# A change to a kernel

A Trainium2 kernel in raw Bass. Each change is traced through the code before it is run; then its result is given, and at the end why.

## The inputs

From the reference program:

~~~python
kernel_name = 'mk_seq_postln_d1_jaxref_r2_6e38d6'
~~~

The reference program's inputs, by name, type and shape:

~~~text
L0_attn_hidden_states: float32 [2, 4096, 512]
L0_attn_in_proj_w: float32 [2048, 512]
L0_attn_conv_w: float32 [1024, 1, 4]
L0_attn_conv_b: float32 [1024]
L0_attn_x_proj_w: float32 [96, 1024]
L0_attn_dt_proj_w: float32 [1024, 64]
L0_attn_dt_proj_b: float32 [1024]
L0_attn_A_log: float32 [1024, 16]
L0_attn_D: float32 [1024]
L0_attn_out_proj_w: float32 [512, 1024]
L0_ffn_W1: float32 [2048, 512]
L0_ffn_b1: float32 [2048]
L0_ffn_W2: float32 [512, 2048]
L0_ffn_b2: float32 [512]
~~~

## The kernel

This version passes the check below.

~~~python
from contextlib import ExitStack
import concourse.bass as bass
from concourse import mybir
F32 = mybir.dt.float32
F32R = mybir.dt.float32r
ALU = mybir.AluOpType
ACT = mybir.ActivationFunctionType
AX = mybir.AxisListType
P = 128
BATCH, SEQ, DM = 2, 4096, 512
DI, NS, KC, DTR = 1024, 16, 4, 64
DFF = 2048
TC = 512
CHUNKS = BATCH * SEQ // TC
CPB = SEQ // TC
NB = DI // P
KM = DM // P
TB = TC // P
HB = NB // 2
XD = DTR + 2 * NS
NJ = DFF // P
EPS_LN = 1e-5
EPS_Q = 1e-5
ONE_UP = 1.0 + 2.0 ** -23
STEPS = 2 * NS
class Chunk:
    def __init__(self, i, j, bases=None):
        self.i, self.j, self.par, self.bases = i, j, j % 2, bases
    def count(self, per_chunk, count):
        base = self.bases[per_chunk] if self.bases else self.i * (2 * per_chunk)
        return base + (self.j * per_chunk + count)
    def token(self):
        return self.i * TC + (self.par * SEQ + self.j // 2 * TC)
    def near(self, d):
        return Chunk(self.i, self.j + d, self.bases)
def wait(eng, sem, chunk, per_chunk, count):
    value = chunk.count(per_chunk, count)
    if not isinstance(value, int) or value > 0:
        eng.wait_ge(sem, value)
def walk(eng, body):
    body(Chunk(0, 0), True, False)
    with eng.Fori(0, CHUNKS // 2 - 1) as i:
        bases = {n: eng.snap(i * (2 * n)) for n in (1, 4, 8, 16, 32, 64, 128)}
        for j in (1, 2):
            body(Chunk(i, j, bases), False, False)
    body(Chunk(CHUNKS // 2 - 1, 1), False, True)
KINDS = {"x": NB, "z": NB, "xd": 1, "ct": 1, "dt": NB, "y": NB, "o": TB}
CONV_STEP = 16
SLOTS = {}
for _tb in range(TB):
    for _s in range(8):
        SLOTS[_s, _tb] = [("x", _s, (_tb,))]
    for _s in range(8, 16):
        SLOTS[_s, _tb] = [("o", (_s - 8) // 2, (_s % 2 * TB + _tb,))]
SLOTS[CONV_STEP, 1] = [("z", 0, tuple(range(KM))), ("z", 1, tuple(range(KM))), ("xd", 0, tuple(range(NB)))]
SLOTS[17, 0] = [("ct", 0, ())]
DT_AT = {17: (0,), 18: (1, 2), 19: (3, 4), 20: (5, 6), 21: (7,)}
for _s, _tiles in DT_AT.items():
    for _n, _i in enumerate(_tiles):
        SLOTS.setdefault((_s, _n), []).append(("dt", _i, ()))
Z_AT = {18: 2, 20: 3, 22: 4, 24: 5, 26: 6, 27: 7}
for _s, _i in Z_AT.items():
    if _s in DT_AT:
        SLOTS[_s, 2], SLOTS[_s, 3] = [("z", _i, (0, 1))], [("z", _i, (2, 3))]
    else:
        for _tb in range(TB):
            SLOTS[_s, _tb] = [("z", _i, (_tb,))]
LN_STEP = 23
Z_SILU_STEP = STEPS - 1
SP_STEP = {19 + 2 * q: q for q in range(4)}
CONV_DONE = [(i // 2) * 2 * KC + 2 * (KC - 1) + i % 2 + 1 for i in range(NB)]
RESIDUAL_STEP = {10 + 2 * tb: tb for tb in range(TB)}
def banks():
    order = [("y", i) for i in range(NB)]
    for s in range(STEPS):
        for tb in range(TB):
            for kind, i, _ in SLOTS.get((s, tb), []):
                if (kind, i) not in order:
                    order.append((kind, i))
    return {name: n % 2 for n, name in enumerate(order)}
BANK = banks()
def mixer_phase(nc, x_tm, x_cm, w_in, conv_w, conv_b, w_xp, w_dt, b_dt, a_log, d_skip, w_out, b_rows, x1):
    ctx = ExitStack()
    with ctx:
        def sb(name, shape, dt=F32):
            return ctx.enter_context(nc.sbuf_tensor(name, shape, dt))
        def sem(name):
            return ctx.enter_context(nc.semaphore(name))
        win = sb("win", [P, 2, KM, P])
        wout = sb("wout", [P, NB, DM])
        wxp = sb("wxp", [P, NB, XD])
        wdt = sb("wdt", [DTR, DI])
        ident = sb("ident", [P, P])
        cw = sb("cw", [P, NB, KC])
        cb = sb("cb", [P, NB])
        bdt = sb("bdt", [P, NB])
        dsk = sb("dsk", [P, NB])
        aneg = sb("aneg", [P, NB, NS])
        minus1 = sb("minus1", [P, 1])
        ones = sb("ones_hb", [P, HB])
        epsln = sb("epsln", [P, 1])
        xt = sb("xt", [P, KM, TC])
        xres = sb("xres", [P, TB, DM])
        xpad = sb("xpad", [P, NB, KC - 1 + TC])
        hist = sb("hist", [P, 2, NB, KC - 1])
        x = sb("x", [P, 2, NB, TC])
        z = sb("z", [P, NB, TC])
        dt = sb("dt", [P, 2, NB, TC])
        dtx = sb("dtx", [P, NB, TC])
        yt = sb("yt", [P, TB, DI])
        bb = sb("bb", [P, 2, TC])
        dbu = sb("dbu", [P, 2, 2, TC])
        h = sb("h", [P, 2, HB, TC])
        carry = sb("carry", [P, 2, NS, NB])
        xdbl = sb("xdbl", [XD, TC])
        ct = sb("ct", [P, 2, TB, XD])
        stats = sb("stats", [P, TB, 6])
        mv = sb("mv", [P, TB, 2])
        lnv = sb("lnv", [P, TB])
        rstd = sb("rstd", [P, TB])
        def quarter(q):
            return slice(2 * q, 2 * q + 2)
        def t2(q):
            return xpad[:, 2 * (q % 2):2 * (q % 2) + 2, KC - 1:]
        def t3(q):
            return xpad[:, HB + 2 * (q % 2):HB + 2 * (q % 2) + 2, KC - 1:]
        G = [ctx.enter_context(nc.psum_tensor(f"gemm{i}", [P, 512], F32)) for i in range(2)]
        DA = [ctx.enter_context(nc.psum_tensor(f"decay{i}", [P, TC], F32)) for i in range(4)]
        HT = [ctx.enter_context(nc.psum_tensor(f"ht{i}", [P, 512], F32)) for i in range(2)]
        weights_in = sem("weights_in")
        alog_in = sem("alog_in")
        win_in = {kind: [sem(f"win_{kind}{i}") for i in range(2)] for kind in "xz"}
        xt_in = {kind: sem(f"xt_{kind}_in") for kind in "xz"}
        x_in = sem("x_in")
        b_out = sem("b_out")
        bb_in = [sem("bb_in0"), sem("bb_in1")]
        x1_out = sem("x1_out")
        consts_set = sem("consts_set")
        ident_zero = sem("ident_zero")
        ident_set = sem("ident_set")
        a_exp = sem("a_exp")
        a_set = sem("a_set")
        full = {kind: sem(f"{kind}_full") for kind in KINDS}
        read = {kind: sem(f"{kind}_read") for kind in KINDS}
        state_zero = sem("state_zero")
        hist_put = sem("hist_put")
        hist_saved = sem("hist_saved")
        conv_step = sem("conv_step")
        x_ready = sem("x_ready")
        z_ready = sem("z_ready")
        abs_ready = sem("abs_ready")
        e_ready = sem("e_ready")
        u_ready = sem("u_ready")
        l1_ready = sem("l1_ready")
        l23_ready = sem("l23_ready")
        s1_ready = sem("s1_ready")
        abs2_ready = sem("abs2_ready")
        s_ready = sem("s_ready")
        log1p_ready = sem("log1p_ready")
        dt_ready = sem("dt_ready")
        dtx_ready = sem("dtx_ready")
        decay_ready = sem("decay_ready")
        dbu_ready = sem("dbu_ready")
        scanned = sem("scanned")
        carried = sem("carried")
        ht_full = sem("ht_full")
        y_added = sem("y_added")
        gated = sem("gated")
        stats_ready = sem("stats_ready")
        stats_seen = sem("stats_seen")
        mv_ready = sem("mv_ready")
        lnv_ready = sem("lnv_ready")
        rstd_ready = sem("rstd_ready")
        x1_ready = sem("x1_ready")
        N_WEIGHTS = 7
        SCANS = NS * NB
        DBUS = NS * HB
        ADDS = STEPS * TB
        def wait_full(eng, kind, chunk, i):
            wait(eng, full[kind], chunk, KINDS[kind], i + 1)
        def wait_read(eng, kind, chunk, i):
            wait(eng, read[kind], chunk, KINDS[kind], i + 1)
        block = ctx.enter_context(nc.Block())
        @block.sync
        def _(sp):
            def load_xt(token, kind):
                sp.dma_start(xt[:, :, :], x_cm.rearrange("(k p) t -> p k t", p=P)[:, :, bass.ds(token, TC)])\
                    .then_inc(xt_in[kind], 16)
            def load_win(kind, i):
                block_of = i + (NB if kind == "z" else 0)
                sp.dma_start(win[:, i % 2, :, :], w_in[block_of]).then_inc(win_in[kind][i % 2], 16)
            def load_bb(c, n):
                wait(sp, dbu_ready, c, DBUS, (n - 1) * HB)
                sp.dma_start(bb[:, n % 2, :], b_rows[c.par, n:n + 1, :].to_broadcast([P, TC])).then_inc(bb_in[n % 2], 16)
            def store_b(f):
                wait_read(sp, "xd", f, 0)
                sp.dma_start(b_rows[f.par, :, :], xdbl[DTR:DTR + NS, :]).then_inc(b_out, 16)
            def store_x1(p, token):
                wait(sp, x1_ready, p, 1, 1)
                sp.dma_start(x1[bass.ds(token, TC), :].rearrange("(a p) e -> p a e", p=P), xres[:, :, :])\
                    .then_inc(x1_out, 16)
            def load_x(p, token):
                wait(sp, x1_out, p, 16, 0)
                sp.dma_start(xres[:, :, :], x_tm[bass.ds(token, TC), :].rearrange("(a p) e -> p a e", p=P))\
                    .then_inc(x_in, 16)
            first = Chunk(0, 0)
            load_xt(0, "x")
            load_win("x", 0)
            load_win("x", 1)
            sp.dma_start(cw[:, :, :], conv_w).then_inc(weights_in, 16)
            for dst, src in ((cb, conv_b), (bdt, b_dt), (dsk, d_skip)):
                sp.dma_start(dst[:, :], src).then_inc(weights_in, 16)
            sp.dma_start(aneg[:, :, :], a_log).then_inc(alog_in, 16)
            sp.dma_start(wxp[:, :, :], w_xp.rearrange("(i p) e -> p i e", p=P)).then_inc(weights_in, 16)
            sp.dma_start(wdt[:, :], w_dt).then_inc(weights_in, 16)
            sp.dma_start(wout[:, :, :], w_out.rearrange("(i p) e -> p i e", p=P)).then_inc(weights_in, 16)
            for i in range(2, NB):
                wait_full(sp, "x", first, i - 2)
                load_win("x", i)
            store_b(first)
            def chunk(c, is_first, is_last):
                p, f = c.near(-1), c.near(1)
                fixed = isinstance(c.i, int)
                tok_c, tok_f, tok_p = (t if fixed else sp.snap(t) for t in (c.token(), f.token(), p.token()))
                if not is_last:
                    if is_first:
                        wait_full(sp, "x", c, NB - 1)
                    else:
                        wait_full(sp, "z", p, NB - 1)
                    load_xt(tok_f, "x")
                    load_win("x", 0)
                    load_win("x", 1)
                wait(sp, b_out, c, 16, 16)
                load_bb(c, 0)
                load_bb(c, 1)
                if not is_first:
                    load_x(p, tok_p)
                if not is_last:
                    for i in range(2, NB):
                        wait_full(sp, "x", f, i - 2)
                        load_win("x", i)
                        if i % 2 == 0:
                            load_bb(c, i // 2 + 1)
                    wait_full(sp, "x", f, NB - 1)
                else:
                    for n in range(2, 5):
                        load_bb(c, n)
                    wait_full(sp, "z", p, NB - 1)
                load_xt(tok_c, "z")
                load_win("z", 0)
                load_win("z", 1)
                for n in range(5, 10):
                    load_bb(c, n)
                for i in (2, 3):
                    wait_full(sp, "z", c, i - 2)
                    load_win("z", i)
                if not is_last:
                    store_b(f)
                for i, n in ((4, 10), (5, 11), (6, 12), (7, 13)):
                    load_bb(c, n)
                    wait_full(sp, "z", c, i - 2)
                    load_win("z", i)
                load_bb(c, 14)
                load_bb(c, 15)
                if not is_first:
                    store_x1(p, tok_p)
            walk(sp, chunk)
            last = Chunk(CHUNKS // 2 - 1, 1)
            load_x(last, last.token())
            store_x1(last, last.token())
            wait(sp, x1_out, last, 16, 16)
        @block.gpsimd
        def _(pool):
            nc.gpsimd.memset(ones[:, :], 1.0).then_inc(consts_set, 1)
            nc.gpsimd.memset(minus1[:, :], -1.0).then_inc(consts_set, 1)
            nc.gpsimd.memset(epsln[:, :], EPS_LN).then_inc(consts_set, 1)
            nc.gpsimd.memset(ident[:, :], 0.0).then_inc(ident_zero, 1)
            pool.wait_ge(consts_set, 3)
            pool.wait_ge(ident_zero, 1)
            nc.gpsimd.affine_select(out=ident[:, :], in_=ident[:, :], compare_op=ALU.not_equal, fill=1.0,
                                    base=0, pattern=[[-1, P]], channel_multiplier=1).then_inc(ident_set, 1)
            def gate(p, i):
                if i == 0:
                    wait(pool, z_ready, p, NB, NB)
                wait_read(pool, "y", p, i)
                nc.gpsimd.tensor_tensor(x[:, p.par, i, :], x[:, p.par, i, :], z[:, i, :], ALU.mult).then_inc(gated, 1)
            def save_state(c, s):
                n, hf = s // 2, s % 2
                wait(pool, scanned, c, SCANS, (s + 1) * HB)
                last = h[:, hf, :, TC - 1]
                nc.gpsimd.tensor_tensor(carry[:, c.par, n, hf * HB:(hf + 1) * HB], last, ones[:, :], ALU.mult)\
                    .then_inc(carried, 1)
            def chunk(c, is_first, is_last):
                for s in range(STEPS):
                    n, hf = s // 2, s % 2
                    if s >= 2:
                        save_state(c, s - 2)
                    elif not is_first:
                        save_state(c.near(-1), STEPS - 2 + s)
                    if hf == 0:
                        wait(pool, bb_in[n % 2], c, NS // 2 * 16, (n // 2 + 1) * 16)
                    for q in (2 * hf, 2 * hf + 1):
                        m = n * HB + q
                        if n == 0:
                            wait(pool, dtx_ready, c, 4, q + 1)
                        wait(pool, scanned, c, SCANS, 2 * (m - 1))
                        nc.gpsimd.tensor_tensor(dbu[:, m % 2, :, :], dtx[:, quarter(q), :],
                                                bb[:, n % 2:n % 2 + 1, :].to_broadcast([P, 2, TC]),
                                                ALU.mult).then_inc(dbu_ready, 1)
                    if 1 <= s <= NB and not is_first:
                        gate(c.near(-1), s - 1)
            walk(pool, chunk)
            for i in range(NB):
                gate(Chunk(CHUNKS // 2 - 1, 1), i)
        @block.scalar
        def _(act):
            act.wait_ge(alog_in, 16)
            nc.scalar.activation(aneg[:, :, :], aneg[:, :, :], ACT.Exp).then_inc(a_exp, 1)
            act.wait_ge(weights_in, 16 * N_WEIGHTS)
            act.wait_ge(consts_set, 3)
            act.wait_ge(a_set, 1)
            def decay(c, s, j):
                n, hf = s // 2, s % 2
                k = s * HB + j
                i = hf * HB + j
                if n == 0 and j % 2 == 0:
                    wait(act, dt_ready, c, 4, i // 2 + 1)
                wait(act, scanned, c, SCANS, k - 3)
                nc.scalar.activation(DA[k % 4][:, :], dt[:, c.par, i, :], ACT.Exp, scale=aneg[:, i, n:n + 1])\
                    .then_inc(decay_ready, 1)
            def take_x(f, i):
                wait_full(act, "x", f, i)
                nc.scalar.activation(xpad[:, i, KC - 1:], G[BANK["x", i]][:, :], ACT.Copy).then_inc(read["x"], 1)
            def silu_x(f, blocks):
                for i in blocks:
                    wait(act, conv_step, f, NB * KC, CONV_DONE[i])
                    nc.scalar.activation(x[:, f.par, i, :], x[:, f.par, i, :], ACT.Silu).then_inc(x_ready, 1)
            def take_xd(f):
                wait_full(act, "xd", f, 0)
                nc.scalar.activation(xdbl[:, :], G[BANK["xd", 0]][0:XD, :], ACT.Copy).then_inc(read["xd"], 1)
            def take_ct(f):
                wait_full(act, "ct", f, 0)
                nc.scalar.activation(ct[:, f.par, :, :],
                                     G[BANK["ct", 0]][:, 0:TB * XD].rearrange("p (a e) -> p a e", e=XD),
                                     ACT.Copy).then_inc(read["ct"], 1)
            def take_dt(f, i):
                wait_full(act, "dt", f, i)
                nc.scalar.activation(dt[:, f.par, i, :], G[BANK["dt", i]][:, :], ACT.Identity, bias=bdt[:, i:i + 1])\
                    .then_inc(read["dt"], 1)
            def softplus_e(f, q):
                if q == 0:
                    wait(act, hist_saved, f, 1, 1)
                wait_read(act, "dt", f, 2 * q + 1)
                nc.scalar.activation(t2(q), dt[:, f.par, quarter(q), :], ACT.Abs).then_inc(abs_ready, 1)
                wait(act, abs_ready, f, 4, q + 1)
                nc.scalar.activation(t2(q), t2(q), ACT.Exp, scale=-1.0).then_inc(e_ready, 1)
            def softplus_ln(f, q):
                wait(act, u_ready, f, 4, q + 1)
                if q >= 2:
                    wait(act, dt_ready, f, 4, q - 1)
                nc.scalar.activation(t3(q), t2(q), ACT.Ln).then_inc(l1_ready, 1)
                wait(act, l1_ready, f, 4, q + 1)
                nc.scalar.activation(t3(q), t3(q), ACT.Ln)
                nc.scalar.activation(t2(q), t2(q), ACT.Ln, bias=minus1[:, :]).then_inc(l23_ready, 1)
            def softplus_abs(f, q):
                wait(act, s1_ready, f, 4, q + 1)
                nc.scalar.activation(t2(q), dt[:, f.par, quarter(q), :], ACT.Abs).then_inc(abs2_ready, 1)
            def softplus_exp(f, q):
                wait(act, s_ready, f, 4, q + 1)
                nc.scalar.activation(t3(q), t3(q), ACT.Exp).then_inc(log1p_ready, 1)
            def take_z(c, i):
                if i == 0:
                    wait(act, gated, c, NB, 0)
                wait_full(act, "z", c, i)
                nc.scalar.activation(z[:, i, :], G[BANK["z", i]][:, :], ACT.Copy).then_inc(read["z"], 1)
            def silu_z(c):
                wait_read(act, "z", c, NB - 1)
                for i in range(NB):
                    nc.scalar.activation(z[:, i, :], z[:, i, :], ACT.Silu).then_inc(z_ready, 1)
            def norm_scale(p):
                wait(act, mv_ready, p, 1, 1)
                nc.scalar.activation(lnv[:, :], mv[:, :, 1], ACT.Ln, bias=epsln[:, :]).then_inc(lnv_ready, 1)
                wait(act, lnv_ready, p, 1, 1)
                nc.scalar.activation(rstd[:, :], lnv[:, :], ACT.Exp, scale=-0.5).then_inc(rstd_ready, 1)
            first = Chunk(0, 0)
            for i in range(NB):
                take_x(first, i)
            silu_x(first, range(NB))
            take_xd(first)
            take_ct(first)
            for i in range(NB):
                take_dt(first, i)
            for q in range(5):
                if q < 4:
                    softplus_e(first, q)
                    softplus_ln(first, q)
                    softplus_abs(first, q)
                if q:
                    softplus_exp(first, q - 1)
            for j in range(HB):
                decay(first, 0, j)
            def chunk(c, is_first, is_last):
                p, f = c.near(-1), c.near(1)
                for s in range(STEPS):
                    for j in range(HB):
                        if s + 1 < STEPS:
                            decay(c, s + 1, j)
                        elif not is_last:
                            decay(f, 0, j)
                        if j == 1 and not is_last:
                            if s - 2 in SP_STEP:
                                softplus_abs(f, SP_STEP[s - 2])
                            if s - 1 in SP_STEP:
                                softplus_ln(f, SP_STEP[s - 1])
                        if j >= 2 and not is_last:
                            for i in DT_AT.get(s - 1, ())[j - 2:j - 1]:
                                take_dt(f, i)
                        if j == 2 and not is_last:
                            if s - 3 in SP_STEP:
                                softplus_exp(f, SP_STEP[s - 3])
                            if s in SP_STEP:
                                softplus_e(f, SP_STEP[s])
                    if s == CONV_STEP:
                        for i in range(HB):
                            if i < 2:
                                take_z(c, i)
                            if not is_last:
                                silu_x(f, (2 * i, 2 * i + 1))
                        if not is_last:
                            take_xd(f)
                    if not is_last:
                        if 1 <= s <= NB:
                            take_x(f, s - 1)
                        if s == CONV_STEP + 2:
                            take_ct(f)
                    if s - 1 in Z_AT:
                        take_z(c, Z_AT[s - 1])
                    if s == LN_STEP + 1 and not is_first:
                        norm_scale(p)
                    if s == Z_SILU_STEP:
                        silu_z(c)
            walk(act, chunk)
            norm_scale(Chunk(CHUNKS // 2 - 1, 1))
        @block.vector
        def _(dve):
            dve.wait_ge(a_exp, 1)
            nc.vector.tensor_scalar(aneg[:, :, :], aneg[:, :, :], -1.0, None, ALU.mult).then_inc(a_set, 1)
            nc.vector.memset(hist[:, :, :, :], 0.0).then_inc(state_zero, 1)
            nc.vector.memset(carry[:, :, :, :], 0.0).then_inc(state_zero, 1)
            dve.wait_ge(weights_in, 16 * N_WEIGHTS)
            dve.wait_ge(state_zero, 2)
            def conv(f):
                wait(dve, hist_saved, f, 1, -1)
                nc.vector.tensor_copy(xpad[:, :, 0:KC - 1], hist[:, f.par, :, :]).then_inc(hist_put, 1)
                wait_full(dve, "o", f.near(-2), TB - 1)
                wait(dve, hist_put, f, 1, 1)
                for i in range(0, NB, 2):
                    for k in range(KC - 1, -1, -1):
                        for e in (i, i + 1):
                            if k == KC - 1:
                                wait_read(dve, "x", f, e)
                                ins = nc.vector.tensor_scalar(x[:, f.par, e, :], xpad[:, e, k:k + TC], cw[:, e, k:k + 1],
                                                              cb[:, e:e + 1], ALU.mult, ALU.add)
                            else:
                                wait(dve, conv_step, f, NB * KC, i * KC + 2 * (KC - 2 - k) + (e - i) + 1)
                                ins = nc.vector.scalar_tensor_tensor(x[:, f.par, e, :], xpad[:, e, k:k + TC],
                                                                     cw[:, e, k:k + 1], x[:, f.par, e, :],
                                                                     ALU.mult, ALU.add)
                            ins.then_inc(conv_step, 1)
                nc.vector.tensor_copy(hist[:, f.par, :, :], xpad[:, :, TC:]).then_inc(hist_saved, 1)
            def softplus_u(f, q):
                wait(dve, e_ready, f, 4, q + 1)
                nc.vector.tensor_scalar(t2(q), t2(q), 1.0, ONE_UP, ALU.add, ALU.max).then_inc(u_ready, 1)
            def softplus_ratio(f, q):
                wait(dve, l23_ready, f, 4, q + 1)
                nc.vector.tensor_tensor(t3(q), t3(q), t2(q), ALU.subtract).then_inc(s1_ready, 1)
            def softplus_s(f, q):
                wait(dve, abs2_ready, f, 4, q + 1)
                nc.vector.tensor_tensor(t3(q), t3(q), t2(q), ALU.subtract).then_inc(s_ready, 1)
            def softplus_sum(f, q):
                wait(dve, log1p_ready, f, 4, q + 1)
                nc.vector.scalar_tensor_tensor(dt[:, f.par, quarter(q), :], dt[:, f.par, quarter(q), :], 0.0, t3(q),
                                               ALU.max, ALU.add).then_inc(dt_ready, 1)
            def softplus(f, s):
                if s - 2 in SP_STEP:
                    softplus_ratio(f, SP_STEP[s - 2])
                if s - 1 in SP_STEP:
                    softplus_u(f, SP_STEP[s - 1])
                if s - 3 in SP_STEP:
                    softplus_s(f, SP_STEP[s - 3])
                if s - 4 in SP_STEP:
                    softplus_sum(f, SP_STEP[s - 4])
            def make_dtx(f, q):
                wait(dve, dt_ready, f, 4, q + 1)
                if q == 0:
                    wait(dve, x_ready, f, NB, NB)
                nc.vector.tensor_tensor(dtx[:, quarter(q), :], dt[:, f.par, quarter(q), :], x[:, f.par, quarter(q), :],
                                        ALU.mult).then_inc(dtx_ready, 1)
            def scan(c, s, j):
                n, hf = s // 2, s % 2
                if j == 0:
                    wait(dve, ht_full, c, ADDS, (s - 1) * TB)
                    wait(dve, carried, c, STEPS, s - 1)
                k = s * HB + j
                i = hf * HB + j
                wait(dve, decay_ready, c, SCANS, k + 1)
                if j % 2 == 0:
                    wait(dve, dbu_ready, c, DBUS, k // 2 + 1)
                nc.vector.tensor_tensor_scan(h[:, hf, j, :], DA[k % 4][:, :], dbu[:, k // 2 % 2, j % 2, :],
                                             carry[:, c.par, n, i:i + 1], ALU.mult, ALU.add).then_inc(scanned, 1)
            def add_to_y(c, s, tb):
                n, hf = s // 2, s % 2
                q = s * TB + tb
                wait(dve, ht_full, c, ADDS, q + 1)
                dst = yt[:, tb, hf * 512:hf * 512 + 512]
                cc = ct[:, c.par, tb, DTR + NS + n:DTR + NS + n + 1]
                if n == 0:
                    ins = nc.vector.tensor_scalar(dst, HT[q % 2][:, :], cc, None, ALU.mult)
                else:
                    wait(dve, y_added, c, ADDS, q - 2 * TB + 1)
                    ins = nc.vector.scalar_tensor_tensor(dst, HT[q % 2][:, :], cc, dst, ALU.mult, ALU.add)
                ins.then_inc(y_added, 1)
            def skip(p, i):
                wait_full(dve, "y", p, i)
                nc.vector.scalar_tensor_tensor(x[:, p.par, i, :], x[:, p.par, i, :], dsk[:, i:i + 1],
                                               G[BANK["y", i]][:, :], ALU.mult, ALU.add).then_inc(read["y"], 1)
            def residual(p, tb):
                if tb == 0:
                    wait(dve, x_in, p, 16, 16)
                wait_full(dve, "o", p, tb)
                nc.vector.tensor_tensor(xres[:, tb, :], G[BANK["o", tb]][:, :], xres[:, tb, :], ALU.add)\
                    .then_inc(read["o"], 1)
            def norm_sums(p):
                for tb in range(TB):
                    wait_read(dve, "o", p, tb)
                    nc.vector.bn_stats(stats[:, tb, :], xres[:, tb, :]).then_inc(stats_ready, 1)
                wait(dve, stats_ready, p, TB, TB)
                dve.sem_inc(stats_seen, 1)
                for tb in range(TB):
                    ins = nc.vector.bn_aggr(mv[:, tb, :], stats[:, tb, :])
                ins.then_inc(mv_ready, 1)
            def norm_apply(p):
                wait(dve, rstd_ready, p, 1, 1)
                for tb in range(TB):
                    ins = nc.vector.tensor_scalar(xres[:, tb, :], xres[:, tb, :], mv[:, tb, 0:1], rstd[:, tb:tb + 1],
                                                  ALU.subtract, ALU.mult)
                ins.then_inc(x1_ready, 1)
            first = Chunk(0, 0)
            conv(first)
            for q in range(5):
                if q < 4:
                    softplus_u(first, q)
                    softplus_ratio(first, q)
                    softplus_s(first, q)
                if q:
                    softplus_sum(first, q - 1)
                    make_dtx(first, q - 1)
            def chunk(c, is_first, is_last):
                p, f = c.near(-1), c.near(1)
                for s in range(STEPS):
                    for j in range(HB):
                        scan(c, s, j)
                        if s:
                            add_to_y(c, s - 1, j)
                        elif not is_first:
                            add_to_y(p, STEPS - 1, j)
                        if j == 0 and not is_last:
                            softplus(f, s)
                    if not is_first:
                        if s == 0:
                            for i in range(NB):
                                skip(p, i)
                        if s in RESIDUAL_STEP:
                            residual(p, RESIDUAL_STEP[s])
                        if s == LN_STEP:
                            norm_sums(p)
                        if s == LN_STEP + 2:
                            norm_apply(p)
                    if not is_last:
                        if s == CONV_STEP:
                            conv(f)
                        if s >= STEPS - 2:
                            for q in range(2 * (s % 2), 2 * (s % 2) + 2):
                                make_dtx(f, q)
            walk(dve, chunk)
            last = Chunk(CHUNKS // 2 - 1, 1)
            for tb in range(TB):
                add_to_y(last, STEPS - 1, tb)
            for i in range(NB):
                skip(last, i)
            for tb in range(TB):
                residual(last, tb)
            norm_sums(last)
            norm_apply(last)
        @block.tensor
        def _(pe):
            pe.wait_ge(ident_set, 1)
            def in_proj(kind, chunk, i, parts, room):
                if 0 in parts:
                    room(kind, chunk, i)
                    if i == 0:
                        wait(pe, xt_in[kind], chunk, 16, 16)
                    wait(pe, win_in[kind][i % 2], chunk, NB // 2 * 16, (i // 2 + 1) * 16)
                for k in parts:
                    ins = nc.tensor.matmul(G[BANK[kind, i]][:, :], win[:, i % 2, k, :], xt[:, k, :],
                                           start=(k == 0), stop=(k == KM - 1))
                if KM - 1 in parts:
                    ins.then_inc(full[kind], 1)
            def x_proj(f, parts, room):
                if 0 in parts:
                    room("xd", f, 0)
                for i in parts:
                    wait(pe, x_ready, f, NB, i + 1)
                    ins = nc.tensor.matmul(G[BANK["xd", 0]][0:XD, :], wxp[:, i, :], x[:, f.par, i, :],
                                           start=(i == 0), stop=(i == NB - 1))
                if NB - 1 in parts:
                    ins.then_inc(full["xd"], 1)
            def transpose_xd(f, room):
                wait_read(pe, "xd", f, 0)
                room("ct", f, 0)
                for tb in range(TB):
                    ins = nc.tensor.transpose(G[BANK["ct", 0]][:, tb * XD:(tb + 1) * XD], xdbl[:, tb * P:(tb + 1) * P],
                                              ident[0:XD, 0:XD])
                ins.then_inc(full["ct"], 1)
            def dt_proj(f, i, room):
                room("dt", f, i)
                nc.tensor.matmul(G[BANK["dt", i]][:, :], wdt[:, i * P:(i + 1) * P], xdbl[0:DTR, :], start=True,
                                 stop=True).then_inc(full["dt"], 1)
            def transpose_y(p, i, room):
                if i == 0:
                    wait(pe, y_added, p, ADDS, ADDS)
                room("y", p, i)
                for tb in range(TB):
                    ins = nc.tensor.transpose(G[BANK["y", i]][:, tb * P:(tb + 1) * P], yt[:, tb, i * P:(i + 1) * P],
                                              ident[:, :])
                ins.then_inc(full["y"], 1)
            def out_proj(p, tb, parts, room):
                if 0 in parts:
                    room("o", p, tb)
                for i in parts:
                    if tb == 0:
                        wait(pe, gated, p, NB, i + 1)
                    ins = nc.tensor.matmul(G[BANK["o", tb]][:, :], x[:, p.par, i, tb * P:(tb + 1) * P], wout[:, i, :],
                                           start=(i == 0), stop=(i == NB - 1))
                if NB - 1 in parts:
                    ins.then_inc(full["o"], 1)
            def transpose_h(c, s, tb):
                q = s * TB + tb
                if tb == 0:
                    wait(pe, scanned, c, SCANS, (s + 1) * HB)
                wait(pe, y_added, c, ADDS, q - 1)
                for j in range(HB):
                    ins = nc.tensor.transpose(HT[q % 2][:, j * P:(j + 1) * P], h[:, s % 2, j, tb * P:(tb + 1) * P],
                                              ident[:, :])
                ins.then_inc(ht_full, 1)
            def rooms(held):
                def room(kind, chunk, i):
                    bank = BANK[kind, i]
                    if held[bank]:
                        wait_read(pe, held[bank][0], held[bank][1], held[bank][2])
                    held[bank] = (kind, chunk, i)
                return room
            def last_z(p):
                held = [None, None]
                for i in (NB - 2, NB - 1):
                    held[BANK["z", i]] = ("z", p, i)
                return held
            first = Chunk(0, 0)
            room = prologue = rooms([None, None])
            for i in range(NB):
                in_proj("x", first, i, range(KM), room)
            pe.wait_ge(weights_in, 16 * N_WEIGHTS)
            x_proj(first, range(NB), room)
            transpose_xd(first, room)
            for i in range(NB):
                dt_proj(first, i, room)
            def chunk(c, is_first, is_last):
                p, f = c.near(-1), c.near(1)
                room = prologue if is_first else rooms(last_z(p))
                def slot(s, tb):
                    for kind, i, parts in SLOTS.get((s, tb), ()):
                        if kind == "z":
                            in_proj("z", c, i, parts, room)
                        elif kind == "o":
                            if not is_first:
                                out_proj(p, i, parts, room)
                        elif not is_last:
                            if kind == "x":
                                in_proj("x", f, i, parts, room)
                            elif kind == "xd":
                                x_proj(f, parts, room)
                            elif kind == "ct":
                                transpose_xd(f, room)
                            else:
                                dt_proj(f, i, room)
                if not is_first:
                    for i in range(NB):
                        transpose_y(p, i, room)
                for s in range(STEPS):
                    for tb in range(TB):
                        transpose_h(c, s, tb)
                        slot(s, tb)
            walk(pe, chunk)
            last = Chunk(CHUNKS // 2 - 1, 1)
            room = rooms(last_z(last))
            for i in range(NB):
                transpose_y(last, i, room)
            for tb in range(TB):
                out_proj(last, tb, range(NB), room)
def ffn_phase(nc, x1, w1, b1, w2, b2, out):
    ctx = ExitStack()
    with ctx:
        def sb(name, shape, dt=F32):
            return ctx.enter_context(nc.sbuf_tensor(name, shape, dt))
        def sem(name):
            return ctx.enter_context(nc.semaphore(name))
        w1q = sb("w1q", [P, KM, DFF], F32R)
        w2q = sb("w2q", [P, NJ, DM], F32R)
        raw = sb("raw", [P, 2, KM * DFF])
        below = sb("below", [P, DFF])
        ident = sb("ident2", [P, P])
        ones = sb("ones", [P, P])
        sums = sb("sums", [P, 2])
        thr = sb("thr", [P, 2, 2])
        b1c = sb("b1c", [P, NJ])
        b2r = sb("b2r", [P, DM])
        epsln = sb("epsln2", [P, 1])
        xr = sb("xr", [P, 2, TB, DM])
        xhi = sb("xhi", [P, KM, TC], F32R)
        xlo = sb("xlo", [P, KM, TC], F32R)
        hr = sb("hr", [P, 2, TC])
        hhi = sb("hhi", [P, 2, TC], F32R)
        hlo = sb("hlo", [P, 2, TC], F32R)
        stats = sb("stats2", [P, TB, 6])
        mv = sb("mv2", [P, TB, 2])
        lnv = sb("lnv2", [P, TB])
        rstd = sb("rstd2", [P, TB])
        XT = [ctx.enter_context(nc.psum_tensor(f"xt_ps{i}", [P, TC], F32)) for i in range(2)]
        HP = [ctx.enter_context(nc.psum_tensor(f"hidden_ps{i}", [P, TC], F32)) for i in range(2)]
        OP = [ctx.enter_context(nc.psum_tensor(f"out_ps{i}", [P, DM], F32)) for i in range(TB)]
        raw_in = sem("raw_in")
        raw2_in = sem("raw2_in")
        bias_in = sem("bias_in")
        consts_set = sem("consts_set2")
        ident_zero = sem("ident_zero2")
        ident_set = sem("ident_set2")
        sums_ready = sem("sums_ready")
        total_ready = sem("total_ready")
        thr_step = sem("thr_step")
        below_ready = sem("below_ready")
        quantised = sem("quantised")
        x_in = [sem("xr_in0"), sem("xr_in1")]
        xt_full = sem("xt_full")
        hi_ready = sem("hi_ready")
        lo_ready = sem("lo_ready")
        hp_full = sem("hp_full")
        relu_done = sem("relu_done")
        hhi_ready = sem("hhi_ready")
        hlo_ready = sem("hlo_ready")
        h_used = sem("h_used")
        res_ready = sem("res_ready")
        added = sem("added")
        stats_ready = sem("stats_ready2")
        stats_seen = sem("stats_seen2")
        mv_ready = sem("mv_ready2")
        lnv_ready = sem("lnv_ready2")
        rstd_ready = sem("rstd_ready2")
        y_ready = sem("y_ready")
        stored = [sem("stored0"), sem("stored1")]
        block = ctx.enter_context(nc.Block())
        PAIRS = CHUNKS // 2
        @block.sync
        def _(sp):
            sp.dma_start(raw[:, 0, :].rearrange("p (k f) -> p k f", k=KM), w1.rearrange("(k p) f -> p k f", p=P))\
                .then_inc(raw_in, 16)
            sp.dma_start(raw[:, 1, :].rearrange("p (j e) -> p j e", j=NJ), w2.rearrange("(j p) e -> p j e", p=P))\
                .then_inc(raw2_in, 16)
            sp.dma_start(b1c[:, :], b1).then_inc(bias_in, 16)
            sp.dma_start(b2r[:, :], b2.rearrange("(o e) -> o e", o=1).to_broadcast([P, DM])).then_inc(bias_in, 16)
            def load(first, par):
                sp.dma_start(xr[:, par, :, :], x1[bass.ds(first, TC), :].rearrange("(a p) e -> p a e", p=P))\
                    .then_inc(x_in[par], 16)
            def store(it, first, par):
                sp.wait_ge(y_ready, it + 1)
                sp.dma_start(out[bass.ds(first, TC), :].rearrange("(a p) e -> p a e", p=P), xr[:, par, :, :])\
                    .then_inc(stored[par], 16)
            load(0, 0)
            load(TC, 1)
            with sp.Fori(0, PAIRS - 1) as i:
                firsts = [sp.snap(i * (2 * TC) + par * TC) for par in range(4)]
                for par in range(2):
                    store(2 * i + par, firsts[par], par)
                    sp.wait_ge(stored[par], i * 16 + 16)
                    load(firsts[par + 2], par)
            for par in range(2):
                store(CHUNKS - 2 + par, (CHUNKS - 2 + par) * TC, par)
            for par in range(2):
                sp.wait_ge(stored[par], PAIRS * 16)
        @block.gpsimd
        def _(pool):
            nc.gpsimd.memset(epsln[:, :], EPS_LN).then_inc(consts_set, 1)
            nc.gpsimd.memset(ones[:, :], 1.0).then_inc(consts_set, 1)
            nc.gpsimd.memset(ident[:, :], 0.0).then_inc(ident_zero, 1)
            pool.wait_ge(ident_zero, 1)
            nc.gpsimd.affine_select(out=ident[:, :], in_=ident[:, :], compare_op=ALU.not_equal, fill=1.0,
                                    base=0, pattern=[[-1, P]], channel_multiplier=1).then_inc(ident_set, 1)
            pool.sem_inc(added, TB)
        def chunk_order(eng, body):
            with eng.Fori(0, PAIRS - 1) as i:
                for par in range(2):
                    body(i, 2 * i + par, par, False)
            body(PAIRS - 1, CHUNKS - 2, 0, False)
            body(PAIRS - 1, CHUNKS - 1, 1, True)
        @block.scalar
        def _(act):
            act.wait_ge(bias_in, 32)
            act.wait_ge(consts_set, 2)
            def split_hi(it):
                for k in range(KM):
                    act.wait_ge(xt_full, it * KM + k + 1)
                    nc.scalar.activation(xhi[:, k, :], XT[k % 2][:, :], ACT.Copy).then_inc(hi_ready, 1)
            split_hi(0)
            def chunk(i, it, par, last):
                for j in range(NJ):
                    act.wait_ge(hp_full, it * NJ + j + 1)
                    if j >= 2:
                        act.wait_ge(hlo_ready, it * NJ + j - 1)
                    nc.scalar.activation(hr[:, j % 2, :], HP[j % 2][:, :], ACT.Relu, bias=b1c[:, j:j + 1])\
                        .then_inc(relu_done, 1)
                if not last:
                    split_hi(it + 1)
                act.wait_ge(mv_ready, it + 1)
                nc.scalar.activation(lnv[:, :], mv[:, :, 1], ACT.Ln, bias=epsln[:, :]).then_inc(lnv_ready, 1)
                act.wait_ge(lnv_ready, it + 1)
                nc.scalar.activation(rstd[:, :], lnv[:, :], ACT.Exp, scale=-0.5).then_inc(rstd_ready, 1)
            chunk_order(act, chunk)
        @block.vector
        def _(dve):
            dve.wait_ge(raw_in, 16)
            nc.vector.tensor_reduce(sums[:, 0:1], raw[:, 0, :], AX.X, ALU.add, apply_absolute_value=True)\
                .then_inc(sums_ready, 1)
            dve.wait_ge(raw2_in, 16)
            nc.vector.tensor_reduce(sums[:, 1:2], raw[:, 1, :], AX.X, ALU.add, apply_absolute_value=True)\
                .then_inc(sums_ready, 1)
            dve.wait_ge(total_ready, 1)
            nc.vector.tensor_scalar(thr[:, :, 0], XT[0][:, 0:2], 0.5 / (DFF * DM), 0.5 * EPS_Q, ALU.mult, ALU.add)\
                .then_inc(thr_step, 1)
            dve.wait_ge(thr_step, 1)
            nc.vector.tensor_scalar(thr[:, :, 1], thr[:, :, 0], -1.0, None, ALU.mult).then_inc(thr_step, 1)
            dve.wait_ge(thr_step, 2)
            for w in range(2):
                wq = (w1q if w == 0 else w2q)[:, :, :].rearrange("p a b -> p (a b)")
                for c in range(KM):
                    part = slice(c * DFF, (c + 1) * DFF)
                    n = w * KM + c
                    if n:
                        dve.wait_ge(quantised, n)
                    nc.vector.tensor_scalar(below[:, :], raw[:, w, part], thr[:, w, 1:2], None, ALU.is_lt)\
                        .then_inc(below_ready, 1)
                    dve.wait_ge(below_ready, n + 1)
                    nc.vector.scalar_tensor_tensor(wq[:, part], raw[:, w, part], thr[:, w, 0:1], below[:, :],
                                                   ALU.is_gt, ALU.subtract).then_inc(quantised, 1)
            def split_lo(it):
                for k in range(KM):
                    dve.wait_ge(hi_ready, it * KM + k + 1)
                    nc.vector.tensor_tensor(xlo[:, k, :], XT[k % 2][:, :], xhi[:, k, :].bitcast(F32), ALU.subtract)\
                        .then_inc(lo_ready, 1)
            split_lo(0)
            def chunk(i, it, par, last):
                for j in range(NJ):
                    dve.wait_ge(relu_done, it * NJ + j + 1)
                    if j >= 2:
                        dve.wait_ge(h_used, it * NJ + j - 1)
                    nc.vector.tensor_copy(hhi[:, j % 2, :], hr[:, j % 2, :]).then_inc(hhi_ready, 1)
                    dve.wait_ge(hhi_ready, it * NJ + j + 1)
                    nc.vector.tensor_tensor(hlo[:, j % 2, :], hr[:, j % 2, :], hhi[:, j % 2, :].bitcast(F32),
                                            ALU.subtract).then_inc(hlo_ready, 1)
                    if j >= 8 and j < 8 + TB:
                        tb = j - 8
                        nc.vector.tensor_tensor(xr[:, par, tb, :], xr[:, par, tb, :], b2r[:, :], ALU.add)\
                            .then_inc(res_ready, 1)
                if not last:
                    split_lo(it + 1)
                dve.wait_ge(h_used, it * NJ + NJ)
                dve.wait_ge(res_ready, it * TB + TB)
                for tb in range(TB):
                    nc.vector.tensor_tensor(xr[:, par, tb, :], OP[tb][:, :], xr[:, par, tb, :], ALU.add).then_inc(added, 1)
                for tb in range(TB):
                    dve.wait_ge(added, it * TB + TB + tb + 1)
                    nc.vector.bn_stats(stats[:, tb, :], xr[:, par, tb, :]).then_inc(stats_ready, 1)
                dve.wait_ge(stats_ready, it * TB + TB)
                dve.sem_inc(stats_seen, 1)
                for tb in range(TB):
                    ins = nc.vector.bn_aggr(mv[:, tb, :], stats[:, tb, :])
                ins.then_inc(mv_ready, 1)
                dve.wait_ge(rstd_ready, it + 1)
                for tb in range(TB):
                    ins = nc.vector.tensor_scalar(xr[:, par, tb, :], xr[:, par, tb, :], mv[:, tb, 0:1],
                                                  rstd[:, tb:tb + 1], ALU.subtract, ALU.mult)
                ins.then_inc(y_ready, 1)
            chunk_order(dve, chunk)
        @block.tensor
        def _(pe):
            pe.wait_ge(consts_set, 2)
            pe.wait_ge(sums_ready, 2)
            nc.tensor.matmul(XT[0][:, 0:2], ones[:, :], sums[:, :], start=True, stop=True).then_inc(total_ready, 1)
            pe.wait_ge(ident_set, 1)
            pe.wait_ge(quantised, 2 * KM)
            def transposes(it, par, i, blocks):
                pe.wait_ge(x_in[par], i * 16 + 16)
                for k in blocks:
                    if k >= 2:
                        pe.wait_ge(lo_ready, it * KM + k - 1)
                    for tb in range(TB):
                        ins = nc.tensor.transpose(XT[k % 2][:, tb * P:(tb + 1) * P],
                                                  xr[:, par, tb, k * P:(k + 1) * P], ident[:, :])
                    ins.then_inc(xt_full, 1)
            transposes(0, 0, 0, range(KM))
            def chunk(i, it, par, last):
                def up(j):
                    if j >= 2:
                        pe.wait_ge(relu_done, it * NJ + j - 1)
                    for k in range(KM):
                        for part in (xhi, xlo):
                            ins = nc.tensor.matmul(HP[j % 2][:, :], w1q[:, k, j * P:(j + 1) * P], part[:, k, :],
                                                   start=(k == 0 and part is xhi), stop=(k == KM - 1 and part is xlo))
                    ins.then_inc(hp_full, 1)
                def down(j):
                    pe.wait_ge(hlo_ready, it * NJ + j + 1)
                    for tb in range(TB):
                        if j == 0:
                            pe.wait_ge(added, it * TB + tb + 1)
                        for part in (hhi, hlo):
                            ins = nc.tensor.matmul(OP[tb][:, :], part[:, j % 2, tb * P:(tb + 1) * P], w2q[:, j, :],
                                                   start=(j == 0 and part is hhi), stop=(j == NJ - 1 and part is hlo))
                    ins.then_inc(h_used, 1)
                pe.wait_ge(lo_ready, it * KM + KM)
                up(0)
                for j in range(NJ):
                    if j + 1 < NJ:
                        up(j + 1)
                    if j == NJ - 2 and not last:
                        transposes(it + 1, 1 - par, i + par, range(2))
                    down(j)
                    if j == NJ - 2 and not last:
                        transposes(it + 1, 1 - par, i + par, range(2, KM))
            chunk_order(pe, chunk)
def build(nc, x_tm, x_cm, w_in, conv_w, conv_b, w_xp, w_dt, b_dt, a_log, d_skip, w_out, w1, b1, w2, b2, out):
    nc.disable_value_cache = True
    b_rows = nc.dram_tensor("b_rows", [2, NS, TC], F32, kind="Internal").ap()
    x1 = nc.dram_tensor("x1", [BATCH * SEQ, DM], F32, kind="Internal").ap()
    mixer_phase(nc, x_tm, x_cm, w_in, conv_w, conv_b, w_xp, w_dt, b_dt, a_log, d_skip, w_out, b_rows, x1)
    ffn_phase(nc, x1, w1, b1, w2, b2, out)
def kernel(L0_attn_hidden_states, L0_attn_in_proj_w, L0_attn_conv_w, L0_attn_conv_b, L0_attn_x_proj_w,
           L0_attn_dt_proj_w, L0_attn_dt_proj_b, L0_attn_A_log, L0_attn_D, L0_attn_out_proj_w,
           L0_ffn_W1, L0_ffn_b1, L0_ffn_W2, L0_ffn_b2):
    import numpy as np
    import concourse.bacc as bacc
    from concourse.bass_utils import run_bass_kernel_spmd
    tokens = np.asarray(L0_attn_hidden_states).reshape(BATCH * SEQ, DM)
    arrays = {
        "x_tm": tokens,
        "x_cm": tokens.T,
        "w_in": np.asarray(L0_attn_in_proj_w).reshape(2 * NB, P, KM, P).transpose(0, 3, 2, 1),
        "conv_w": np.asarray(L0_attn_conv_w).reshape(NB, P, KC).transpose(1, 0, 2),
        "conv_b": np.asarray(L0_attn_conv_b).reshape(NB, P).T,
        "w_xp": np.asarray(L0_attn_x_proj_w).T,
        "w_dt": np.asarray(L0_attn_dt_proj_w).T,
        "b_dt": np.asarray(L0_attn_dt_proj_b).reshape(NB, P).T,
        "a_log": np.asarray(L0_attn_A_log).reshape(NB, P, NS).transpose(1, 0, 2),
        "d_skip": np.asarray(L0_attn_D).reshape(NB, P).T,
        "w_out": np.asarray(L0_attn_out_proj_w).T,
        "w1": np.asarray(L0_ffn_W1).T,
        "b1": np.asarray(L0_ffn_b1).reshape(NJ, P).T,
        "w2": np.asarray(L0_ffn_W2).T,
        "b2": L0_ffn_b2,
    }
    arrays = {name: np.ascontiguousarray(a) for name, a in arrays.items()}
    nc = bacc.Bacc("TRN2", target_bir_lowering=False, num_devices=1)
    args = [nc.dram_tensor(name, a.shape, F32, kind="ExternalInput").ap() for name, a in arrays.items()]
    out = nc.dram_tensor("out", [BATCH * SEQ, DM], F32, kind="ExternalOutput").ap()
    build(nc, *args, out)
    r = run_bass_kernel_spmd(nc, [arrays], core_ids=[0])
    return np.asarray(r.results[0]["out"]).reshape(BATCH, SEQ, DM)
~~~

## The check

Each version is built for the chip and then run in the instruction-level simulator with its race detector on. The run must end, and the outputs must be finite and agree with the reference within bounds. A version can fail by a data race, a semaphore race, a deadlock, NaN or inf, wrong values, a read of memory that it has not written, or a refusal by the build. The simulator fills memory that was never written with NaN and refuses most reads of bytes that still belong to an earlier tile.

## Change 1, to the kernel above

~~~diff
--- before.py
+++ after.py
@@ -58,13 +58,10 @@
 for _s, _tiles in DT_AT.items():
     for _n, _i in enumerate(_tiles):
         SLOTS.setdefault((_s, _n), []).append(("dt", _i, ()))
-Z_AT = {18: 2, 20: 3, 22: 4, 24: 5, 26: 6, 27: 7}
+Z_AT = {22: 2, 23: 3, 24: 4, 25: 5, 26: 6, 28: 7}
 for _s, _i in Z_AT.items():
-    if _s in DT_AT:
-        SLOTS[_s, 2], SLOTS[_s, 3] = [("z", _i, (0, 1))], [("z", _i, (2, 3))]
-    else:
-        for _tb in range(TB):
-            SLOTS[_s, _tb] = [("z", _i, (_tb,))]
+    for _tb in range(TB):
+        SLOTS[_s, _tb] = [("z", _i, (_tb,))]
 LN_STEP = 23
 Z_SILU_STEP = STEPS - 1
 SP_STEP = {19 + 2 * q: q for q in range(4)}
@@ -256,11 +253,11 @@
                     load_win("z", i)
                 if not is_last:
                     store_b(f)
-                for i, n in ((4, 10), (5, 11), (6, 12), (7, 13)):
+                load_bb(c, 10)
+                for i, n in ((4, 11), (5, 12), (6, 13), (7, 14)):
                     load_bb(c, n)
                     wait_full(sp, "z", c, i - 2)
                     load_win("z", i)
-                load_bb(c, 14)
                 load_bb(c, 15)
                 if not is_first:
                     store_x1(p, tok_p)
@@ -408,8 +405,6 @@
                         elif not is_last:
                             decay(f, 0, j)
                         if j == 1 and not is_last:
-                            if s - 2 in SP_STEP:
-                                softplus_abs(f, SP_STEP[s - 2])
                             if s - 1 in SP_STEP:
                                 softplus_ln(f, SP_STEP[s - 1])
                         if j >= 2 and not is_last:
@@ -420,6 +415,8 @@
                                 softplus_exp(f, SP_STEP[s - 3])
                             if s in SP_STEP:
                                 softplus_e(f, SP_STEP[s])
+                        if j == 3 and s - 2 in SP_STEP and not is_last:
+                            softplus_abs(f, SP_STEP[s - 2])
                     if s == CONV_STEP:
                         for i in range(HB):
                             if i < 2:
@@ -488,8 +485,6 @@
                     softplus_u(f, SP_STEP[s - 1])
                 if s - 3 in SP_STEP:
                     softplus_s(f, SP_STEP[s - 3])
-                if s - 4 in SP_STEP:
-                    softplus_sum(f, SP_STEP[s - 4])
             def make_dtx(f, q):
                 wait(dve, dt_ready, f, 4, q + 1)
                 if q == 0:
@@ -564,7 +559,7 @@
                             add_to_y(c, s - 1, j)
                         elif not is_first:
                             add_to_y(p, STEPS - 1, j)
-                        if j == 0 and not is_last:
+                        if j == 1 and not is_last:
                             softplus(f, s)
                     if not is_first:
                         if s == 0:
@@ -579,6 +574,8 @@
                     if not is_last:
                         if s == CONV_STEP:
                             conv(f)
+                        if s - 4 in SP_STEP:
+                            softplus_sum(f, SP_STEP[s - 4])
                         if s >= STEPS - 2:
                             for q in range(2 * (s % 2), 2 * (s % 2) + 2):
                                 make_dtx(f, q)
~~~

### Trace

1. Hunks in order.
- `Z_AT` becomes `{22: 2, 23: 3, 24: 4, 25: 5, 26: 6, 28: 7}`, one K-part per `tb`. This touches `SLOTS`, `BANK` (G banks), `full/read["z"]` and the ACT `take_z` steps.
- The sync queue issues `load_bb(c, 10)` first, then pairs (4,11), (5,12), (6,13), (7,14), then 15. This touches `bb`, `win`, `bb_in` and `win_in["z"]`.
- ACT `softplus_abs` moves from j==1 to j==3 of the same step (t2, `abs2_ready`).
- DVE `softplus_sum` leaves `softplus()`, and `softplus(f, s)` moves from j==0 to j==1.
- `softplus_sum` now runs at the end of step 23+2q (dt, t3, `dt_ready`).

2. SLOTS clashes. `DT_AT` uses steps 17 to 21 and `CONV_STEP` is 16, so keys (22..26, 28; tb) are free and plain assignment loses nothing. Each z block gets parts 0, 1, 2, 3 at tb 0 to 3. `0 in parts` takes the room and weight waits, and `KM - 1 in parts` increments `full`.

3. Banks. The order is y0-7 (0-7), x0-7 (8-15), o0-3 (16-19), z0=20, z1=21, xd=22, ct=23, dt0-7=24-31, z2-7=32-37. Each kind alternates 0/1 in issue order. `last_z` puts z6 in bank 0 and z7 in bank 1, so both entries of `held` are set. Does any bank change hands without a wait? `room` consults `held[bank]` dynamically: z2 waits for dt6's read, z3 for dt7's, z4 for z2's, z7 for z5's. In the last chunk, where dt is skipped, z2 waits for z0's read. A bank is never split between open groups, because the next holder waits for the ACT read of the finished one.

4. Could these room waits close a cycle? The limits: DVE `scan(s,0)` needs `ht_full` through step s-2. `add_to_y(c, s-1, j)` in DVE step s needs PE transpose (s-1, j), hence PE past slot (s-1, j-1). ACT step s at j waits `scanned` at 4(s+1)+j-3, that is, scan (s, j).
- dt3 (19,0) needs dt1 read, at ACT 19 j=2. dt5 (20,0) needs dt3 read at ACT 20 j=2, reached after scan(20,2), which follows add(19,1) and needs slot (19,0) only.
- dt6 (20,1) needs dt4 read at ACT 20 j=3, after scan(20,3), which needs slot (19,1). dt7 (21,0) needs dt5 read at ACT 21 j=2, which needs slot (20,0).
- z2 (22,0) needs dt6 read at ACT 21 j=3: scan(21,3) needs slot (20,1). z3 (23,0) needs dt7 read at ACT 22 j=2: scan(22,2) needs slot (21,0).
- z4 (24,0) needs `take_z(2)` at the end of ACT 23, which needs slot (22,3). That follows transpose (22,3), whose `y_added` wait q-1=90 is add(22,1) in DVE step 23.
- z5, z6 repeat this one step later each; z7 at 28 needs z5 read at ACT 26.
Every dependency points backwards, so no cycle arises.

5. z consumers. ACT takes z2..z7 at s=23, 24, 25, 26, 27, 29, in index order, so the count `i + 1` names the right block. `silu_z` at s=31 waits for the eighth read.

6. Sync queue. Does moving z late starve `bb`? `load_bb(11)` waits `dbu_ready` 40 and stands before the wait on full z2, so dbu n=11 (step 22) does not depend on z2. `load_bb(12)` follows full z2, slot (22,3), which needs only DVE step 23 j=1; n=12 is first used at step 24. `load_bb(13)` follows full z3 (DVE 24), used at 26; 14 follows full z4 (DVE 25), used at 28; 15 follows full z5 (DVE 26), used at 30.
Weights: `load_win(z,4)` follows full z2 and is needed at (24,0); 5 follows z3, needed at 25; 6 follows z4 at (24,3), needed at (26,0); 7 follows z5, needed at 28. The intervening `load_bb(14)` waits 52, whose last dbu (m=51) waits `scanned` 100, step 24. No starvation.

7. DMA counts. Each `bb` slot has its own semaphore, and load n waits `dbu_ready` (n-1)*4, meaning all uses of n-2 are complete. Two loads of one parity are therefore never in flight together, and the DMA warning about shared semaphores is satisfied. `win` slot i%2 is overwritten only after `full` of i-2.

8. Softplus order, q=0: e at ACT 19 j2; u at DVE 20 j1; ln at ACT 20 j1; ratio at DVE 21 j1; abs at ACT 21 j3; s at DVE 22 j1; exp at ACT 22 j2; sum at end of DVE 23. Does ACT wait on a DVE step needing later ACT work? ln at ACT 20 j1 needs u after scan(20,1); decay(20,1) was issued in ACT 19. In step 22 the DVE waits `e_ready` 2 (ACT 21 j2) and `abs2_ready` 1 (ACT 21 j3), both before ACT 22. Then ln(1) at ACT 22 j1 and exp(0) at j2 follow DVE 22 j1. All clear.

9. Is t2 or t3 overwritten early, now that e(q+1) precedes abs(q)? They use opposite halves by `q % 2`. e(2) writes t2(0) at ACT 23 j2, after exp(0) waited `s_ready`, so the DVE read is complete. abs(0) overwrites t2(0) only after `s1_ready`. ln(2) writes t3(0) behind `wait(act, dt_ready, f, 4, q - 1)` = 1, which is sum(0).

10. Does the later sum deadlock that last wait? ln(2) sits in ACT 24 j1, after decay(25,1), which waits for scan(24,1), already past DVE step 23's end. ln(3) at ACT 26 j1 needs sum(1) at the end of DVE 25, behind `norm_apply`. That waits for `rstd_ready` from ACT 24's end, after `take_z(3)`; z3's slot (23,3) needs only DVE 24 j1. Sound.

11. dt consumers. sum(3) lands at the end of step 29, `make_dtx` at 30 and 31 waits `dt_ready`, and `decay(f, 0, j)` at ACT 31 waits it too. The next write of xpad, `take_x` at s=1, follows `decay(c, 1, j)` in ACT step 0, which waits `dt_ready` 4. Sum writes dt after s, which waited `abs2_ready`, so abs has finished reading. The five sums and aborted cases for the last chunk: there are four sums, not five, and all sit under `not is_last`.

12. Weighing. No new operand shape or engine appears. The riskiest new ordering is ln(2) overwriting t3(0) after a delayed sum; `wait(act, dt_ready, f, 4, q - 1)` closes it. The bb 11 load placed before `wait_full(sp, "z", c, i - 2)` avoids the stall. The forecast is a pass.

Verdict before the run: it passes the check (chance of passing: 93 in 100).

### Result

The version passed the check.

## Why change 1 passed

A near version deadlocked:

~~~text
DeadlockException: Deadlock detected!
simulate(): machine quiescent with 34 timeline(s) still parked — deadlock:
  core 0 I-125: parked on SemWait { wait: SyncWait { sync_type: semaphore, id: 119, ant_name: Some("z_full"), wait_mode: sem_ge_imm, wait_value: Some(3), wait_reg: None }, receive_overhead_ns: 0 }
  core 0 I-14709: parked on SemWait { wait: SyncWait { sync_type: semaphore, id: 154, ant_name: Some("y_added"), wait_mode: sem_ge_imm, wait_value: Some(85), wait_reg: None }, receive_overhead_ns: 29 }
[cut]
~~~

From that version to this one:

~~~diff
--- before.py
+++ after.py
@@ -254,9 +254,9 @@
                 if not is_last:
                     store_b(f)
-                for i, n in ((4, 10), (5, 11), (6, 12), (7, 13)):
+                load_bb(c, 10)
+                for i, n in ((4, 11), (5, 12), (6, 13), (7, 14)):
                     load_bb(c, n)
                     wait_full(sp, "z", c, i - 2)
                     load_win("z", i)
-                load_bb(c, 14)
                 load_bb(c, 15)
                 if not is_first:
~~~

The easiest place to break was the sync queue, which issues `bb` loads between waits on the z blocks. The new `Z_AT` puts z2 at step 22, and step 22 itself uses `bb` row 11.

In the near version, the pair (4, 10) reaches `wait_full(sp, "z", c, i - 2)` with i=4, so it waits for `z_full` 3 before row 11 is requested. I-125 is parked on exactly that value. Row 11 feeds the Pool's products for n=11, and `scan(22, 0)` waits for them. DVE therefore never reaches `add_to_y(c, 21, 0)`, which would bring `y_added` to 85. PE is parked on 85 in `transpose_h(c, 21, 2)`, since q=86 and q-1=85. z2 comes later in PE's order, so `z_full` cannot reach 3. The message names the two parked ends; the links between them come from the code.

The passing version issues `load_bb(c, 10)` before the loop and pairs i=4 with row 11, so row 11 is loaded before the wait. The later rows also have room: 12 waits behind z2 and is used at step 24, 13 behind z3 at 26, 14 behind z4 at 28, and 15 behind z5 at 30.

In the original kernel the same loop was safe for row 11 because z2 sat at step 18.

The deciding rule, from the code, is that a queue parked on a wait issues nothing behind it.

On a chip. No chip run of this version is shown, and a pass in the simulator leaves that open.

The trace in hindsight. The forecast was right. Step 6 decided it: row 11 "stands before the wait on full z2". Its figures recount correctly: `load_bb(11)` waits for 40, `load_bb(14)` waits for 52, and m=51 waits for `scanned` 100.

Step 3 is false in one phrase: "the next holder waits for the ACT read". For z0 after o2, the read is DVE's, because `residual` increments `read["o"]`; the y reads are DVE's too, in `skip`. Its conclusion holds, since `room` waits on whichever holder was recorded.

The run settles the doubts about starvation and cycles of waits in steps 4, 6, 8 and 10 for the simulated schedule. No step rested on left-out lines.

To carry over. When matmul blocks move to later steps, check each wait on them in the DMA issue queue: every load behind that wait must be first needed only after the block can finish, with the block's own step included.
